# A change to a kernel

A Trainium2 kernel in raw Bass. Each change is traced through the code before it is run; then its result is given, and at the end why.

## The inputs

From the reference program:

~~~python
kernel_name = 'mk_early_fusion_embed_d2_tok_img256_r4_e0e86b'
~~~

The reference program's inputs, by name, type and shape:

~~~text
x: float32 [4, 1, 128, 512]
x_txt: int32 [4, 128]
L0_tok_W: float32 [64, 64]
L0_tok_b: float32 [64]
L0_tok_pos_embed: float32 [1, 1024, 64]
L0_txt_ple_table: float32 [32000, 512]
L0_attn_Wq: float32 [64, 64]
L0_attn_Wk: float32 [64, 64]
L0_attn_Wv: float32 [64, 64]
L0_ffn_Wq_pk: float32 [64, 512]
L0_ffn_pk_keys: float32 [2, 64, 8, 32]
L0_ffn_Wq: float32 [64, 512]
L0_ffn_keys_table: float32 [32768, 64]
L0_ffn_values_table: float32 [32768, 64]
L0_ffn_Wo: float32 [512, 64]
L1_attn_W_qkv: float32 [64, 192]
L1_attn_b_qkv: float32 [192]
L1_attn_W_proj: float32 [64, 64]
L1_attn_b_proj: float32 [64]
L1_ffn_gate_w: float32 [64, 8]
L1_ffn_gate_b: float32 [8]
L1_ffn_W1: float32 [8, 64, 128]
L1_ffn_b1: float32 [8, 128]
L1_ffn_W2: float32 [8, 128, 64]
L1_ffn_b2: float32 [8, 64]
~~~

## The kernel

This version passes the check below. Parts that the changes do not touch are left out, as marked.

~~~python
from contextlib import ExitStack
import concourse.bass as bass
from concourse import mybir
F32 = mybir.dt.float32
BF16 = mybir.dt.bfloat16
I32 = mybir.dt.int32
U32 = mybir.dt.uint32
ALU = mybir.AluOpType
ACT = mybir.ActivationFunctionType
AX = mybir.AxisListType
P = 128
BATCH, MELS, FRAMES, PATCH = 4, 128, 512, 8
D = 64
PATCHES = (MELS // PATCH) * (FRAMES // PATCH)
TEXT = 128
TOKENS = PATCHES + TEXT
NT = TOKENS // P
PT_TILES = PATCHES // P
FJ = FRAMES // PATCH
VOCAB, PLE_GROUPS, PLE_LAYER = 32000, 8, 3
HEADS, KEYS, DK, TOPK = 8, 64, 32, 16
SLOTS = KEYS * KEYS
RING = 4
EXPERTS, HID = 8, 128
EPS = 1e-5
BANK = 512
LOWEST = -3.4028234663852886e38
# ... lines 28 to 33 stand in the diff
_col = 0
for _a, _n in ROWS:
    if BLOCKS and BLOCKS[-1][2] == _n:
        BLOCKS[-1][1] += 1
# ... lines 38 to 47 stand in the diff
        def sb(name, shape, dt=F32):
            return ctx.enter_context(nc.sbuf_tensor(name, shape, dt))
        def ps(name, shape, dt=F32):
            return ctx.enter_context(nc.psum_tensor(name, shape, dt))
        def sem(name):
            return ctx.enter_context(nc.semaphore(name))
        ident = sb("ident", [P, P])
        ident_h = sb("ident_h", [P, P], BF16)
        causal = sb("causal", [P, P], BF16)
        iota_c = sb("iota_c", [P, CAND])
        head_off = sb("head_off", [P, HEADS])
        tokw = sb("tokw", [D, D])
        posb = sb("posb", [P, PT_TILES, D])
        tokb = sb("tokb", [P, D])
        w0 = sb("w0", [D, 3, D])
        wpk = sb("wpk", [D, 2 * HEADS * DK])
        keys_bd = sb("keys_bd", [P, 4, 4 * KEYS])
        wqm = sb("wqm", [D, HEADS * D])
        wo_s = sb("wo_s", [P, 4, D])
        wqkv = sb("wqkv", [D, 3 * D])
        bq = sb("bq", [D, 2])
        bq8 = sb("bq8", [D, 1])
        bv = sb("bv", [P, D])
        wproj = sb("wproj", [D, D])
        bproj = sb("bproj", [P, D])
        gw = sb("gw", [D, EXPERTS])
        gb = sb("gb", [P, EXPERTS])
        w1_s = sb("w1_s", [D, EXPERTS, HID])
        b1_s = sb("b1_s", [HID, EXPERTS])
        w2_s = sb("w2_s", [HID, EXPERTS, D])
        b2_s = sb("b2_s", [P, EXPERTS, D])
        ids_s = sb("ids_s", [P, BATCH], I32)
        ids_f = sb("ids_f", [P, 2, BATCH])
        ids_u = sb("ids_u", [P, BATCH], U32)
        text = sb("text", [P, BATCH, D])
# ... lines 83 to 102 stand in the diff
        top_v = sb("top_v", [P, 2 * HEADS, TOPK])
        top_i = sb("top_i", [P, 2 * HEADS, TOPK], U32)
        top_f = sb("top_f", [P, 2 * HEADS, TOPK])
        cand_v = sb("cand_v", [P, HEADS, CAND])
        cand_v2 = sb("cand_v2", [P, HEADS, CAND])
        cand_i = sb("cand_i", [P, HEADS, CAND])
        fin_v = sb("fin_v", [P, HEADS, TOPK])
        fin_p = sb("fin_p", [P, HEADS, TOPK], U32)
        fin_f = sb("fin_f", [P, HEADS, TOPK])
        hot = sb("hot", [P, 2 * TOPK, CAND])
        row_f = sb("row_f", [P, HEADS * TOPK])
        w_sum = sb("w_sum", [P, 2, HEADS])
# ... lines 115 to 122 stand in the diff
        q1T = sb("q1T", [D, P])
# ... lines 124 to 137 stand in the diff
        w_loaded_dve = sem("w_loaded_dve")
        keys_zeroed = sem("keys_zeroed")
# ... lines 140 to 148 left out
        patch_free = sem("patch_free")
        dve_step = sem("dve_step")
# ... lines 151 to 168 stand in the diff
        sims_copied = sem("sims_copied")
# ... lines 170 to 173 left out
        rows_landed = [sem(f"rows_landed{n}") for n in range(RING)]
# ... lines 175 to 180 stand in the diff
        headsT_ready = sem("headsT_ready")
        headsT_copied = sem("headsT_copied")
        mem_out_ready = sem("mem_out_ready")
        qkv1_ready = sem("qkv1_ready")
        qkv1_ready_dve = sem("qkv1_ready_dve")
        qk1_copied = sem("qk1_copied")
        v1_ready = sem("v1_ready")
        logits_ready = sem("logits_ready")
        logits_shifted = sem("logits_shifted")
        gate_exp = sem("gate_exp")
# ... lines 191 to 196 stand in the diff
        @block.sync
        def _(sp):
# ... lines 199 to 205 stand in the diff
            loads = [
                (tokw[:], tok_wT), (posb[:], pos.rearrange("(t p) e -> p t e", p=P)),
                (tokb[:], tok_b.partition_broadcast(P)),
                (w0[:, 0, :], wqT), (w0[:, 1, :], wkT), (w0[:, 2, :], wvT),
                (wpk[:], wq_pk), (wqm[:], wq_mem), (wo_s[:], wo.rearrange("(c p) e -> p c e", p=P)),
                (wqkv[:], w_qkv), (bq[:, 0:1], b_qkv[0:D].unsqueeze(1)), (bq[:, 1:2], b_qkv[D:2 * D].unsqueeze(1)),
                (bv[:], b_qkv[2 * D:3 * D].partition_broadcast(P)),
                (wproj[:], w_proj), (bproj[:], b_proj.partition_broadcast(P)),
                (gw[:], gate_w), (gb[:], gate_b.partition_broadcast(P)),
                (w1_s[:], w1.rearrange("e d k -> d e k")),
                (b1_s[:], b1T), (w2_s[:], w2.rearrange("e k d -> k e d")),
                (b2_s[:].rearrange("p e d -> p (e d)"), b2.rearrange("e d -> (e d)").partition_broadcast(P)),
            ]
            for dst, src in loads:
                sp.dma_start(dst, src).then_inc(const_loaded, 16)
            sp.wait_ge(const_loaded, 16 * len(loads))
            for s in (w_loaded_pe, w_loaded_act, w_loaded_dve):
                sp.sem_inc(s, 1)
            sp.wait_ge(keys_zeroed, 1)
            for p in range(2):
                for g in range(HEADS):
                    r = DK * (g % 4)
                    sp.dma_start(keys_bd[r:r + DK, 2 * p + g // 4, KEYS * (g % 4):KEYS * (g % 4) + KEYS],
                                 keysT[p, g]).then_inc(keys_loaded, 16)
# ... lines 230 to 233 left out
        def _(pool):
            def step(ins):
                ins.then_inc(pool_step, 1)
                take(pool, pool_step)
            pool.memset(keys_bd[:], 0.0).then_inc(keys_zeroed, 1)
# ... lines 239 to 249 left out
            pool.sem_inc(masks_ready, 1)
            pool.sem_inc(masks_ready_dve, 1)
# ... lines 252 to 256 left out
            with pool.Fori(0, BATCH) as _b:
                for i in range(NT):
                    take(pool, rows_chosen)
                    for g in range(HEADS):
                        take(pool, slot_free[g % RING])
                        for r in range(TOPK):
                            c = g * TOPK + r
                            pool.indirect_dma_start(
                                out=rows[:, g % RING, r, :], out_offset=None, in_=kv_table,
                                in_offset=bass.IndirectOffsetOnAxis(ap=row_i[:, i, c:c + 1], axis=0),
                            ).then_inc(rows_landed[g % RING], 16)
# ... lines 268 to 457 stand in the diff
            V = nc.vector
# ... lines 459 to 513 stand in the diff
                for a, na, nb, c in BLOCKS:
                    if na == 1:
                        o, s0, s1 = dst[:, :, c:c + nb], first[:, :, a:a + 1], second[:, :, 0:nb]
                        last = V.tensor_tensor(o, s0.broadcast_to([P, HEADS, nb]), s1, ALU.add)
                    elif nb == 1:
                        o, s0, s1 = dst[:, :, c:c + na], first[:, :, a:a + na], second[:, :, 0:1]
                        last = V.tensor_tensor(o, s0, s1.broadcast_to([P, HEADS, na]), ALU.add)
                    else:
                        o = dst[:, :, c:c + na * nb].rearrange("p g (a b) -> p g a b", b=nb)
                        s0 = first[:, :, a:a + na].unsqueeze(3).broadcast_to([P, HEADS, na, nb])
                        s1 = second[:, :, 0:nb].unsqueeze(2).broadcast_to([P, HEADS, na, nb])
                        last = V.tensor_tensor(o, s0, s1, ALU.add)
# ... lines 526 to 546 stand in the diff
                    step(V.tensor_tensor(hot[:], place.unsqueeze(2).broadcast_to([P, 2 * TOPK, CAND]),
                                         iota_c[:].unsqueeze(1).broadcast_to([P, 2 * TOPK, CAND]), ALU.is_equal))
                    hot4 = hot[:].rearrange("p (g r) c -> p g r c", g=2)
# ... lines 550 to 556 stand in the diff
                take(dve, fin_exp)
                step(V.tensor_reduce(w_sum[:, 0, :], row_w[:, i, :, :], AX.X, ALU.add))
# ... lines 559 to 564 stand in the diff
                    dve.wait_ge(rows_landed[g % RING], b * (PER_USE * (HEADS // RING) * NT) + PER_USE * use)
                    dve.sem_inc(rows_seen, 1)
                    take(dve, rows_seen)
# ... lines 568 to 617 stand in the diff
            step(V.tensor_scalar(ids_f[:, 1, :], ids_f[:, 0, :], 0.0, float(VOCAB), ALU.is_lt, ALU.mult))
            step(V.tensor_tensor(ids_f[:, 0, :], ids_f[:, 0, :], ids_f[:, 1, :], ALU.add))
            step(V.tensor_scalar(ids_f[:, 0, :], ids_f[:, 0, :], 0.0, float(VOCAB - 1), ALU.max, ALU.min))
            V.tensor_scalar(ids_u[:], ids_f[:, 0, :], float(PLE_GROUPS), float(PLE_LAYER),
                            ALU.mult, ALU.add).then_inc(text_ids_ready, 1)
            step(V.memset(gate[:, 2:8, :], -1.0))
            take(dve, w_loaded_dve)
            step(V.tensor_tensor(posb[:], posb[:], tokb[:].unsqueeze(1).broadcast_to([P, PT_TILES, D]), ALU.add))
# ... lines 626 to 652 stand in the diff
        "wq_pk": a["L0_ffn_Wq_pk"], "keysT": a["L0_ffn_pk_keys"].transpose(0, 2, 3, 1),
        "wq_mem": a["L0_ffn_Wq"],
        "kv_table": np.concatenate([a["L0_ffn_keys_table"], a["L0_ffn_values_table"]], axis=1),
        "wo": a["L0_ffn_Wo"], "w_qkv": a["L1_attn_W_qkv"], "b_qkv": a["L1_attn_b_qkv"],
        "w_proj": a["L1_attn_W_proj"], "b_proj": a["L1_attn_b_proj"],
        "gate_w": a["L1_ffn_gate_w"], "gate_b": a["L1_ffn_gate_b"],
        "w1": a["L1_ffn_W1"], "b1T": a["L1_ffn_b1"].T, "w2": a["L1_ffn_W2"], "b2": a["L1_ffn_b2"],
# ... lines 660 to 665 left out
    build(nc, out=out, **args)
    result = run_bass_kernel_spmd(nc, [arrays], core_ids=[0])
    return result.results[0]["out"]
~~~

## The check

Each version is built for the chip and then run in the instruction-level simulator with its race detector on. The run must end, and the outputs must be finite and agree with the reference within bounds. A version can fail by a data race, a semaphore race, a deadlock, NaN or inf, wrong values, a read of memory that it has not written, or a refusal by the build. The simulator fills memory that was never written with NaN and refuses most reads of bytes that still belong to an earlier tile. The race detector takes semaphore waits and drains, with what follows from them, as order. Queue order serves between TensorE's matmuls and transposes, except in the row-tile case below; on another engine it does not order a compute instruction's write after an earlier compute instruction's read, whatever the distance. It also counts as data races, when nothing orders them, two engines on one PSUM bank and 32-partition quadrant, reads included; two matmuls from different row tiles of one tiling mode into one bank and quadrant; and two Pool instructions in which different Q7 cores both read or both write the same 16 partitions, the cores being counted from each operand's start partition. A wait on an engine's compute instruction covers its earlier compute instructions. Most reads of SBUF or PSUM bytes last written under another tensor's name are refused, padding included.

## Change 1, to the kernel above

~~~diff
--- before.py
+++ after.py
@@ -28,6 +28,11 @@
 MASKED = -1e30
 PER_USE = 16 * TOPK
 RSQRT_SEED = float(0x5F3759DF)
+LEAD = 3
+ATTEND = 2
+BACK = 1 + ATTEND * HEADS + 3 + ATTEND + 5
+SELECT = ATTEND + 2 + 12
+FRONT = 3 * NT
 ROWS = [(a, TOPK // (a + 1)) for a in range(TOPK)]
 CAND = sum(n for _, n in ROWS)
 BLOCKS = []
@@ -38,10 +43,26 @@
     else:
         BLOCKS.append([_a, 1, _n, _col])
     _col += _n
+def order(*lengths):
+    spots = [((k + 0.5) / n, chain) for chain, n in enumerate(lengths) for k in range(n)]
+    return [chain for _, chain in sorted(spots)]
+def run(chains, lengths):
+    for chain in order(*lengths):
+        if chains[chain] is not None:
+            next(chains[chain])
+    for c in chains:
+        assert c is None or next(c, None) is None
+def chain_of(*chains):
+    for c in chains:
+        yield from c
+def tile_spot(j):
+    return (3 * BANK + j * P) if j < 4 else (BANK + (j - 4) * P)
+class Scratch:
+    pass
 def take(engine, sem, n=1):
     engine.wait_ge(sem, n)
     engine.sem_inc(sem, -n)
-def build(nc, x, ids, tok_wT, tok_b, pos, ple, wqT, wkT, wvT, wq_pk, keysT, wq_mem, kv_table, wo,
+def build(nc, x_in, ids, tok_wT, tok_b, pos, ple, wqT, wkT, wvT, wq_pk, keysT, wq_mem, kv_table, wo,
           w_qkv, b_qkv, w_proj, b_proj, gate_w, gate_b, w1, b1T, w2, b2, out):
     ctx = ExitStack()
     with ctx:
@@ -83,20 +104,9 @@
         h = sb("h", [P, BATCH * NT, D])
         patch = sb("patch", [P, PT_TILES, D])
         patchT = sb("patchT", [D, P])
-        st6 = sb("st6", [P, 6])
-        mv = sb("mv", [P, 2])
-        rs = sb("rs", [P, 8])
-        rsi = sb("rsi", [P, 2], I32)
-        xn = sb("xn", [P, D])
-        xnT = sb("xnT", [D, P])
         qk0 = sb("qk0", [D, 2, TOKENS])
         v0 = sb("v0", [P, NT, D])
         xn2T = sb("xn2T", [D, NT, P])
-        probs = sb("probs", [P, TOKENS])
-        probsT = sb("probsT", [P, TOKENS])
-        nmax = sb("nmax", [P, 1])
-        rsum = sb("rsum", [P, 2])
-        rinv = sb("rinv", [P, 2])
         qpkT = sb("qpkT", [P, BANK])
         sims = sb("sims", [P, 2 * HEADS, KEYS])
         sims2 = sb("sims2", [P, 2 * HEADS, KEYS])
@@ -115,8 +125,9 @@
         row_i = sb("row_i", [P, NT, HEADS * TOPK], U32)
         row_w = sb("row_w", [P, NT, HEADS, TOPK])
         rows = sb("rows", [P, RING, TOPK, 2 * D])
-        kv = sb("kv", [P, NT, 2, HEADS, D])
+        kv = sb("kv", [P, 2, HEADS, D])
         kT = sb("kT", [P, 4, TOKENS])
+        vm = sb("vm", [P, NT, HEADS * D])
         qmT = sb("qmT", [P, BANK])
         cx = sb("cx", [P, BANK])
         cxT = sb("cxT", [P, BANK])
@@ -124,14 +135,40 @@
         k1T = sb("k1T", [D, TOKENS])
         v1 = sb("v1", [P, NT, D])
         gate = sb("gate", [P, 8, EXPERTS])
+        gate_sum = sb("gate_sum", [P, 2])
         gelT = sb("gelT", [HID, EXPERTS, P])
         ysc = sb("ysc", [P, EXPERTS, D])
         ysum = sb("ysum", [P, D])
         outt = sb("outt", [P, D])
-        pS = ps("pS", [P, 3 * BANK])
-        pT = ps("pT", [P, 3 * BANK])
-        pM = ps("pM", [P, BANK])
-        pO = ps("pO", [P, BANK])
+        def scratch(n):
+            t = Scratch()
+            t.ps = ps(f"{n}_ps", [P, 4 * BANK])
+            t.O = t.ps[:, 0:BANK]
+            t.M = t.ps[:, 3 * BANK:4 * BANK]
+            t.st6 = sb(f"{n}_st6", [P, 6])
+            t.mv = sb(f"{n}_mv", [P, 2])
+            t.rs = sb(f"{n}_rs", [P, 8])
+            t.rsi = sb(f"{n}_rsi", [P, 2], I32)
+            t.xn = sb(f"{n}_xn", [P, D])
+            t.xnT = sb(f"{n}_xnT", [D, P])
+            t.probs = sb(f"{n}_probs", [P, TOKENS])
+            t.probsT = sb(f"{n}_probsT", [P, TOKENS])
+            t.nmax = sb(f"{n}_nmax", [P, 1])
+            t.rsum = sb(f"{n}_rsum", [P, 1])
+            t.rinv = sb(f"{n}_rinv", [P, 1])
+            t.xn_ready = sem(f"{n}_xn_ready")
+            t.xn_free = sem(f"{n}_xn_free")
+            t.xnT_ready = sem(f"{n}_xnT_ready")
+            t.xnT_copied = sem(f"{n}_xnT_copied")
+            t.scores_ready = sem(f"{n}_scores_ready")
+            t.negmax_ready = sem(f"{n}_negmax_ready")
+            t.probs_ready = sem(f"{n}_probs_ready")
+            t.probsT_ready = sem(f"{n}_probsT_ready")
+            t.probsT_copied = sem(f"{n}_probsT_copied")
+            t.ctx_ready = sem(f"{n}_ctx_ready")
+            t.ctx_read = sem(f"{n}_ctx_read")
+            return t
+        x, y = scratch("back"), scratch("select")
         const_loaded = sem("const_loaded")
         w_loaded_pe = sem("w_loaded_pe")
         w_loaded_act = sem("w_loaded_act")
@@ -151,18 +188,8 @@
         patchT_ready = sem("patchT_ready")
         patchT_copied = sem("patchT_copied")
         emb_ready = sem("emb_ready")
-        xn_ready = sem("xn_ready")
-        xn_free = sem("xn_free")
-        xnT_ready = sem("xnT_ready")
-        xnT_copied = sem("xnT_copied")
         qkv0_ready = sem("qkv0_ready")
         qkv0_copied = sem("qkv0_copied")
-        scores_ready = sem("scores_ready")
-        negmax_ready = sem("negmax_ready")
-        probs_ready = sem("probs_ready")
-        probsT_ready = sem("probsT_ready")
-        probsT_copied = sem("probsT_copied")
-        ctx_ready = sem("ctx_ready")
         qpk_ready = sem("qpk_ready")
         qpk_copied = sem("qpk_copied")
         sims_ready = sem("sims_ready")
@@ -175,6 +202,7 @@
         rows_seen = sem("rows_seen")
         slot_free = [sem(f"slot_free{n}") for n in range(RING)]
         kv_ready = sem("kv_ready")
+        kv_free = sem("kv_free")
         kq_ready = sem("kq_ready")
         kq_copied = sem("kq_copied")
         heads_ready = sem("heads_ready")
@@ -191,6 +219,7 @@
         hidden_ready = sem("hidden_ready")
         gelu_ready = sem("gelu_ready")
         experts_ready = sem("experts_ready")
+        experts_read = sem("experts_read")
         out_ready = sem("out_ready")
         out_stored = sem("out_stored")
         block = ctx.enter_context(nc.Block())
@@ -199,7 +228,7 @@
             sp.dma_start(ids_s[:], ids).then_inc(ids_loaded, 16)
             def load_patches(b):
                 for m in range(MELS // PATCH):
-                    src = x[b, 0, m * PATCH:(m + 1) * PATCH, :].rearrange("p (j f) -> j p f", f=PATCH)
+                    src = x_in[b, 0, m * PATCH:(m + 1) * PATCH, :].rearrange("p (j f) -> j p f", f=PATCH)
                     dst = patch[FJ * (m % 2):FJ * (m % 2) + FJ, m // 2, :].rearrange("j (p f) -> j p f", f=PATCH)
                     sp.dma_start(dst, src).then_inc(patch_loaded, 16)
             load_patches(0)
@@ -268,190 +297,245 @@
         @block.tensor
         def _(pe):
             mm = nc.tensor.matmul
-            def transpose_xn():
-                take(pe, xn_ready)
-                nc.tensor.transpose(pM[0:D, 0:P], xn[:], ident[:]).then_inc(xnT_ready, 1)
-                take(pe, xnT_copied)
-                pe.sem_inc(xn_free, 1)
-            def attend(heads):
-                def scores(q, k, _v, n, masked):
-                    for c in range(0, n * P, BANK):
-                        e = min(c + BANK, n * P)
-                        diag = masked and e == n * P
-                        last = mm(pS[:, c:e], q, k[:, c:e], start=True, stop=not diag)
-                        if diag:
-                            last = mm(pS[:, e - P:e], ident_h[:], causal[:], start=False, stop=True)
-                    last.then_inc(scores_ready, 1)
-                scores(*heads[0])
-                for m, (_q, _k, v, n, _) in enumerate(heads):
-                    take(pe, probs_ready)
-                    for j in range(n):
-                        last = nc.tensor.transpose(pT[:, j * P:(j + 1) * P], probs[:, j * P:(j + 1) * P], ident[:])
-                    last.then_inc(probsT_ready, 1)
-                    if m + 1 < len(heads):
-                        scores(*heads[m + 1])
-                    take(pe, probsT_copied)
-                    for j in range(n):
-                        last = mm((pO, pM)[m % 2][:, 0:D], probsT[:, j * P:(j + 1) * P], v(j),
-                                  start=(j == 0), stop=(j == n - 1))
-                    last.then_inc(ctx_ready, 1)
+            def transpose_xn(t):
+                take(pe, t.xn_ready)
+                nc.tensor.transpose(t.M[0:D, 0:P], t.xn[:], ident[:]).then_inc(t.xnT_ready, 1)
+                take(pe, t.xnT_copied)
+                pe.sem_inc(t.xn_free, 1)
+            def attend(t, q, k, v, n, masked):
+                for c in range(0, n * P, BANK):
+                    e = min(c + BANK, n * P)
+                    diag = masked and e == n * P
+                    last = mm(t.ps[:, c:e], q, k[:, c:e], start=True, stop=not diag)
+                    if diag:
+                        last = mm(t.ps[:, e - P:e], ident_h[:], causal[:], start=False, stop=True)
+                last.then_inc(t.scores_ready, 1)
+                yield
+                take(pe, t.probs_ready)
+                for j0 in range(0, n, 4):
+                    for j in range(j0, min(j0 + 4, n)):
+                        o = tile_spot(j)
+                        last = nc.tensor.transpose(t.ps[:, o:o + P], t.probs[:, j * P:(j + 1) * P], ident[:])
+                    last.then_inc(t.probsT_ready, 1)
+                for j0 in range(0, n, 4):
+                    take(pe, t.probsT_copied)
+                    for j in range(j0, min(j0 + 4, n)):
+                        last = mm(t.O[:, 0:D], t.probsT[:, j * P:(j + 1) * P], v(j), start=(j == 0), stop=(j == n - 1))
+                last.then_inc(t.ctx_ready, 1)
+                yield
             def front():
                 for i in range(NT):
                     if i < PT_TILES:
                         if i == 0:
                             take(pe, patch_loaded, 16 * (MELS // PATCH))
-                        nc.tensor.transpose(pM[0:D, 0:P], patch[:, i, :], ident[:]).then_inc(patchT_ready, 1)
+                        nc.tensor.transpose(y.M[0:D, 0:P], patch[:, i, :], ident[:]).then_inc(patchT_ready, 1)
                         take(pe, patchT_copied)
-                        mm(pO[:, 0:D], patchT[:], tokw[:], start=True, stop=True).then_inc(emb_ready, 1)
-                    transpose_xn()
-                    mm(pM[0:D, 0:P], w0[:, 0, :], xnT[:], start=True, stop=True)
-                    mm(pM[0:D, P:2 * P], w0[:, 1, :], xnT[:], start=True, stop=True)
-                    mm(pM[:, 2 * P:2 * P + D], xnT[:], w0[:, 2, :], start=True, stop=True).then_inc(qkv0_ready, 1)
+                        mm(y.O[:, 0:D], patchT[:], tokw[:], start=True, stop=True).then_inc(emb_ready, 1)
+                        if i == PT_TILES - 1:
+                            pe.sem_inc(patch_free, 1)
+                    yield
+                    yield
+                    transpose_xn(y)
+                    mm(y.M[0:D, 0:P], w0[:, 0, :], y.xnT[:], start=True, stop=True)
+                    mm(y.M[0:D, P:2 * P], w0[:, 1, :], y.xnT[:], start=True, stop=True)
+                    mm(y.M[:, 2 * P:2 * P + D], y.xnT[:], w0[:, 2, :], start=True, stop=True).then_inc(qkv0_ready, 1)
                     take(pe, qkv0_copied)
-                pe.sem_inc(patch_free, 1)
+                    yield
             def select(i):
-                attend([(qk0[:, 0, i * P:(i + 1) * P], qk0[:, 1, :], lambda j: v0[:, j, :], NT, False)])
-                transpose_xn()
+                yield from attend(y, qk0[:, 0, i * P:(i + 1) * P], qk0[:, 1, :], lambda j: v0[:, j, :], NT, False)
+                yield
+                transpose_xn(y)
                 for c in range(4):
-                    last = mm(pM[:, c * P:(c + 1) * P], wpk[:, c * P:(c + 1) * P], xn2T[:, i, :], start=True, stop=True)
+                    last = mm(y.M[:, c * P:(c + 1) * P], wpk[:, c * P:(c + 1) * P], xn2T[:, i, :], start=True, stop=True)
                 last.then_inc(qpk_ready, 1)
                 take(pe, qpk_copied)
                 for c in range(4):
-                    last = mm(pS[:, c * 256:(c + 1) * 256], qpkT[:, c * P:(c + 1) * P], keys_bd[:, c, :],
+                    last = mm(y.ps[:, c * 256:(c + 1) * 256], qpkT[:, c * P:(c + 1) * P], keys_bd[:, c, :],
                               start=True, stop=True)
                 last.then_inc(sims_ready, 1)
+                yield
                 take(pe, sims_seen)
+                for _ in range(12):
+                    yield
             def back(i):
                 take(pe, kv_ready)
                 for c in range(4):
-                    nc.tensor.transpose(pT[:, c * P:(c + 1) * P], kv[:, i, 0, 2 * c:2 * c + 2, :].rearrange("p g d -> p (g d)"), ident[:])
+                    nc.tensor.transpose(x.O[:, c * P:(c + 1) * P], kv[:, 0, 2 * c:2 * c + 2, :].rearrange(
+                        "p g d -> p (g d)"), ident[:])
                 for c in range(4):
-                    last = mm(pM[:, c * P:(c + 1) * P], wqm[:, c * P:(c + 1) * P], xn2T[:, i, :], start=True, stop=True)
+                    last = mm(x.M[:, c * P:(c + 1) * P], wqm[:, c * P:(c + 1) * P], xn2T[:, i, :], start=True, stop=True)
                 last.then_inc(kq_ready, 1)
                 take(pe, kq_copied)
-                heads = []
+                yield
                 for g in range(HEADS):
                     r = D * (g % 2)
-                    heads.append((qmT[r:r + D, (g // 2) * P:(g // 2 + 1) * P], kT[r:r + D, g // 2, :],
-                                  lambda j, g=g: kv[:, j, 1, g, :], i + 1, True))
-                attend(heads)
-                take(pe, heads_ready)
+                    yield from attend(x, qmT[r:r + D, (g // 2) * P:(g // 2 + 1) * P], kT[r:r + D, g // 2, :],
+                                      lambda j, g=g: vm[:, j, g * D:(g + 1) * D], i + 1, True)
+                    take(pe, x.ctx_read)
                 for c in range(4):
-                    last = nc.tensor.transpose(pM[:, c * P:(c + 1) * P], cx[:, c * P:(c + 1) * P], ident[:])
+                    last = nc.tensor.transpose(x.M[:, c * P:(c + 1) * P], cx[:, c * P:(c + 1) * P], ident[:])
                 last.then_inc(headsT_ready, 1)
                 take(pe, headsT_copied)
                 for c in range(4):
-                    last = mm(pO[:, 0:D], cxT[:, c * P:(c + 1) * P], wo_s[:, c, :], start=(c == 0), stop=(c == 3))
+                    last = mm(x.O[:, 0:D], cxT[:, c * P:(c + 1) * P], wo_s[:, c, :], start=(c == 0), stop=(c == 3))
                 last.then_inc(mem_out_ready, 1)
-                transpose_xn()
-                mm(pM[0:D, 0:P], wqkv[:, 0:D], xnT[:], start=True, stop=True)
-                mm(pM[0:D, P:2 * P], wqkv[:, D:2 * D], xnT[:], start=True, stop=True).then_inc(qkv1_ready, 1)
-                mm(pO[:, 0:D], xnT[:], wqkv[:, 2 * D:3 * D], start=True, stop=True)\
-                    .then_inc(qkv1_ready_dve, 1)
+                yield
+                yield
+                transpose_xn(x)
+                mm(x.M[0:D, 0:P], wqkv[:, 0:D], x.xnT[:], start=True, stop=True)
+                mm(x.M[0:D, P:2 * P], wqkv[:, D:2 * D], x.xnT[:], start=True, stop=True).then_inc(qkv1_ready, 1)
+                mm(x.O[:, 0:D], x.xnT[:], wqkv[:, 2 * D:3 * D], start=True, stop=True).then_inc(qkv1_ready_dve, 1)
                 take(pe, qk1_copied)
                 take(pe, v1_ready)
-                attend([(q1T[:], k1T[:], lambda j: v1[:, j, :], i + 1, True)])
-                take(pe, heads_ready)
-                nc.tensor.transpose(pM[0:D, 0:P], cx[:, 0:D], ident[:]).then_inc(headsT_ready, 1)
+                yield
+                yield from attend(x, q1T[:], k1T[:], lambda j: v1[:, j, :], i + 1, True)
+                take(pe, x.ctx_read)
+                nc.tensor.transpose(x.M[0:D, 0:P], cx[:, 0:D], ident[:]).then_inc(headsT_ready, 1)
                 take(pe, headsT_copied)
-                mm(pO[:, 0:D], cxT[0:D, 0:P], wproj[:], start=True, stop=True).then_inc(mem_out_ready, 1)
-                transpose_xn()
-                mm(pM[:, 0:EXPERTS], xnT[:], gw[:], start=True, stop=True).then_inc(logits_ready, 1)
+                mm(x.O[:, 0:D], cxT[0:D, 0:P], wproj[:], start=True, stop=True).then_inc(mem_out_ready, 1)
+                yield
+                yield
+                transpose_xn(x)
+                mm(x.M[:, 0:EXPERTS], x.xnT[:], gw[:], start=True, stop=True).then_inc(logits_ready, 1)
                 for e in range(EXPERTS):
-                    last = mm(pS[:, e * P:(e + 1) * P], w1_s[:, e, :], xnT[:], start=True, stop=True)
+                    last = mm(x.ps[:, BANK + e * P:BANK + (e + 1) * P], w1_s[:, e, :], x.xnT[:], start=True, stop=True)
                 last.then_inc(hidden_ready, 1)
+                yield
                 take(pe, gelu_ready)
                 for e in range(EXPERTS):
-                    last = mm(pO[:, e * D:(e + 1) * D], gelT[:, e, :], w2_s[:, e, :], start=True, stop=True)
+                    last = mm(x.O[:, e * D:(e + 1) * D], gelT[:, e, :], w2_s[:, e, :], start=True, stop=True)
                 last.then_inc(experts_ready, 1)
+                yield
+                take(pe, experts_read)
+                yield
             take(pe, masks_ready)
             take(pe, w_loaded_pe)
-            front()
+            for _ in front():
+                pass
             pe.wait_ge(keys_loaded, 16 * 2 * HEADS)
+            for i in range(LEAD):
+                for _ in select(i):
+                    pass
+            with pe.Fori(0, BATCH - 1):
+                for i in range(NT):
+                    if i + LEAD < NT:
+                        run((back(i), None, select(i + LEAD)), (BACK, HEADS, SELECT))
+                    elif i + LEAD == NT:
+                        run((back(i), None, chain_of(front(), select(0))), (BACK, HEADS, FRONT + SELECT))
+                    else:
+                        run((back(i), None, select(i + LEAD - NT)), (BACK, HEADS, SELECT))
             for i in range(NT):
-                select(i)
-            with pe.Fori(0, BATCH - 1):
-                front()
-                for i in range(NT):
-                    back(i)
-                    select(i)
-            for i in range(NT):
-                back(i)
+                if i + LEAD < NT:
+                    run((back(i), None, select(i + LEAD)), (BACK, HEADS, SELECT))
+                elif i < NT - 1:
+                    run((back(i), None), (BACK, HEADS))
+                else:
+                    run((back(i),), (BACK,))
         @block.scalar
         def _(act):
             def copy(dst, src, done, scale=1.0):
                 nc.scalar.activation(dst, src, ACT.Copy, scale=scale).then_inc(done, 1)
-            def copy_xnT(dst):
-                take(act, xnT_ready)
-                copy(dst, pM[0:D, 0:P], xnT_copied)
-            def attend(lengths):
-                for m, n in enumerate(lengths):
-                    take(act, negmax_ready)
-                    nc.scalar.activation(probs[:, 0:n * P], pS[:, 0:n * P], ACT.Exp, bias=nmax[:],
-                                         accum_out=rsum[:, m % 2:m % 2 + 1]).then_inc(probs_ready, 1)
-                    take(act, probsT_ready)
-                    copy(probsT[:, 0:n * P], pT[:, 0:n * P], probsT_copied)
+            def copy_xnT(t, dst):
+                take(act, t.xnT_ready)
+                copy(dst, t.M[0:D, 0:P], t.xnT_copied)
+            def attend(t, n):
+                yield
+                take(act, t.negmax_ready)
+                nc.scalar.activation(t.probs[:, 0:n * P], t.ps[:, 0:n * P], ACT.Exp, bias=t.nmax[:],
+                                     accum_out=t.rsum[:]).then_inc(t.probs_ready, 1)
+                for j in range(0, n, 4):
+                    take(act, t.probsT_ready)
+                    o, m = tile_spot(j), min(4, n - j) * P
+                    copy(t.probsT[:, j * P:j * P + m], t.ps[:, o:o + m], t.probsT_copied)
+                yield
             def front():
                 for i in range(NT):
                     if i < PT_TILES:
                         take(act, patchT_ready)
-                        copy(patchT[:], pM[0:D, 0:P], patchT_copied)
-                    copy_xnT(xnT[:])
+                        copy(patchT[:], y.M[0:D, 0:P], patchT_copied)
+                    yield
+                    yield
+                    copy_xnT(y, y.xnT[:])
                     take(act, qkv0_ready)
                     nc.scalar.activation(qk0[:, :, i * P:(i + 1) * P],
-                                         pM[0:D, 0:2 * P].rearrange("d (w t) -> d w t", w=2), ACT.Copy)
-                    copy(v0[:, i, :], pM[:, 2 * P:2 * P + D], qkv0_copied)
+                                         y.M[0:D, 0:2 * P].rearrange("d (w t) -> d w t", w=2), ACT.Copy)
+                    copy(v0[:, i, :], y.M[:, 2 * P:2 * P + D], qkv0_copied)
+                    yield
             def select(i):
-                attend([NT])
-                copy_xnT(xn2T[:, i, :])
+                yield from attend(y, NT)
+                yield
+                copy_xnT(y, xn2T[:, i, :])
                 take(act, qpk_ready)
-                copy(qpkT[:], pM[:], qpk_copied)
+                copy(qpkT[:], y.M, qpk_copied)
                 take(act, sims_ready)
-                copy(sims[:].rearrange("p g k -> p (g k)"), pS[:, 0:2 * HEADS * KEYS], sims_copied)
+                copy(sims[:].rearrange("p g k -> p (g k)"), y.ps[:, 0:2 * HEADS * KEYS], sims_copied)
+                yield
+                for _ in range(11):
+                    yield
                 take(act, fin_ready)
                 nc.scalar.activation(row_w[:, i, :, :], fin_v[:], ACT.Exp).then_inc(fin_exp, 1)
-            def store(b, i):
-                take(act, out_ready)
-                act.dma_start(out[b, i * P:(i + 1) * P, :], outt[:]).then_inc(out_stored, 16)
+                yield
             def back(b, i):
                 take(act, kq_ready)
                 nc.scalar.activation(kT[:, :, i * P:(i + 1) * P],
-                                     pT[:, 0:4 * P].rearrange("p (c t) -> p c t", c=4), ACT.Copy)
-                copy(qmT[:], pM[:], kq_copied, scale=D ** -0.5)
-                attend([i + 1] * HEADS)
+                                     x.O.rearrange("p (c t) -> p c t", c=4), ACT.Copy)
+                copy(vm[:, i, :], kv[:, 1, :, :].rearrange("p g d -> p (g d)"), kv_free)
+                copy(qmT[:], x.M, kq_copied, scale=D ** -0.5)
+                yield
+                for g in range(HEADS):
+                    yield from attend(x, i + 1)
                 take(act, headsT_ready)
-                copy(cxT[:], pM[:], headsT_copied)
-                copy_xnT(xnT[:])
+                copy(cxT[:], x.M, headsT_copied)
+                yield
+                yield
+                copy_xnT(x, x.xnT[:])
                 take(act, qkv1_ready)
-                nc.scalar.activation(q1T[:], pM[0:D, 0:P], ACT.Identity, bias=bq8[:], scale=D ** -0.5)
-                nc.scalar.activation(k1T[:, i * P:(i + 1) * P], pM[0:D, P:2 * P], ACT.Identity,
+                nc.scalar.activation(q1T[:], x.M[0:D, 0:P], ACT.Identity, bias=bq8[:], scale=D ** -0.5)
+                nc.scalar.activation(k1T[:, i * P:(i + 1) * P], x.M[0:D, P:2 * P], ACT.Identity,
                                      bias=bq[:, 1:2]).then_inc(qk1_copied, 1)
-                attend([i + 1])
+                yield
+                yield from attend(x, i + 1)
                 take(act, headsT_ready)
-                copy(cxT[0:D, 0:P], pM[0:D, 0:P], headsT_copied)
-                copy_xnT(xnT[:])
+                copy(cxT[0:D, 0:P], x.M[0:D, 0:P], headsT_copied)
+                yield
+                yield
+                copy_xnT(x, x.xnT[:])
                 take(act, logits_shifted)
                 nc.scalar.activation(gate[:, 1, :], gate[:, 0, :], ACT.Exp,
-                                     accum_out=w_sum[:, 1, 0:1]).then_inc(gate_exp, 1)
+                                     accum_out=gate_sum[:, 0:1]).then_inc(gate_exp, 1)
+                yield
                 take(act, hidden_ready)
                 for e in range(EXPERTS):
-                    last = nc.scalar.activation(gelT[:, e, :], pS[:, e * P:(e + 1) * P], ACT.Gelu,
+                    last = nc.scalar.activation(gelT[:, e, :], x.ps[:, BANK + e * P:BANK + (e + 1) * P], ACT.Gelu,
                                                 bias=b1_s[:, e:e + 1])
                 last.then_inc(gelu_ready, 1)
-                store(b, i)
+                yield
+                take(act, out_ready)
+                act.dma_start(out[b, i * P:(i + 1) * P, :], outt[:]).then_inc(out_stored, 16)
+                yield
             take(act, w_loaded_act)
             nc.scalar.activation(bq8[:], bq[:, 0:1], ACT.Copy, scale=D ** -0.5).then_inc(bq8_ready, 1)
             take(act, bq8_ready)
-            front()
+            for _ in front():
+                pass
+            for i in range(LEAD):
+                for _ in select(i):
+                    pass
+            with act.Fori(0, BATCH - 1) as b:
+                for i in range(NT):
+                    if i + LEAD < NT:
+                        run((back(b, i), None, select(i + LEAD)), (BACK, HEADS, SELECT))
+                    elif i + LEAD == NT:
+                        run((back(b, i), None, chain_of(front(), select(0))), (BACK, HEADS, FRONT + SELECT))
+                    else:
+                        run((back(b, i), None, select(i + LEAD - NT)), (BACK, HEADS, SELECT))
             for i in range(NT):
-                select(i)
-            with act.Fori(0, BATCH - 1) as b:
-                front()
-                for i in range(NT):
-                    back(b, i)
-                    select(i)
-            for i in range(NT):
-                back(BATCH - 1, i)
+                if i + LEAD < NT:
+                    run((back(BATCH - 1, i), None, select(i + LEAD)), (BACK, HEADS, SELECT))
+                elif i < NT - 1:
+                    run((back(BATCH - 1, i), None), (BACK, HEADS))
+                else:
+                    run((back(BATCH - 1, i),), (BACK,))
             act.wait_ge(out_stored, 16)
         @block.vector
         def _(dve):
@@ -459,55 +543,55 @@
             def step(ins):
                 ins.then_inc(dve_step, 1)
                 take(dve, dve_step)
-            def layer_norm(src):
-                step(V.bn_stats(st6[:], src))
-                step(V.bn_aggr(mv[:], st6[:]))
-                step(V.tensor_scalar(rs[:, 0:1], mv[:, 1:2], EPS, None, ALU.add))
+            def layer_norm(t, src):
+                rs = t.rs
+                step(V.bn_stats(t.st6[:], src))
+                step(V.bn_aggr(t.mv[:], t.st6[:]))
+                step(V.tensor_scalar(rs[:, 0:1], t.mv[:, 1:2], EPS, None, ALU.add))
                 V.tensor_scalar(rs[:, 1:2], rs[:, 0:1], 0.5, None, ALU.mult)
-                step(V.tensor_scalar(rsi[:, 0:1], rs[:, 0:1].bitcast(I32), 1, None, ALU.logical_shift_right))
-                step(V.tensor_scalar(rs[:, 2:3].bitcast(I32), rsi[:, 0:1], -1.0, RSQRT_SEED, ALU.mult, ALU.add))
-                y = 2
+                step(V.tensor_scalar(t.rsi[:, 0:1], rs[:, 0:1].bitcast(I32), 1, None, ALU.logical_shift_right))
+                step(V.tensor_scalar(rs[:, 2:3].bitcast(I32), t.rsi[:, 0:1], -1.0, RSQRT_SEED, ALU.mult, ALU.add))
+                r = 2
                 for _ in range(3):
-                    step(V.scalar_tensor_tensor(rs[:, 4:5], rs[:, y:y + 1], rs[:, 1:2], rs[:, y:y + 1],
+                    step(V.scalar_tensor_tensor(rs[:, 4:5], rs[:, r:r + 1], rs[:, 1:2], rs[:, r:r + 1],
                                                 ALU.mult, ALU.mult))
-                    step(V.scalar_tensor_tensor(rs[:, 5 - y:6 - y], rs[:, 4:5], 1.5, rs[:, y:y + 1],
+                    step(V.scalar_tensor_tensor(rs[:, 5 - r:6 - r], rs[:, 4:5], 1.5, rs[:, r:r + 1],
                                                 ALU.subtract, ALU.mult, reverse0=True))
-                    y = 5 - y
-                take(dve, xn_free)
-                V.tensor_scalar(xn[:], src, mv[:, 0:1], rs[:, y:y + 1], ALU.subtract, ALU.mult).then_inc(xn_ready, 1)
-            def row_max(n):
-                take(dve, scores_ready)
-                V.tensor_reduce(nmax[:], pS[:, 0:n * P], AX.X, ALU.max, negate=True).then_inc(negmax_ready, 1)
-            def attend(lengths, finish):
-                row_max(lengths[0])
-                for m in range(len(lengths)):
-                    if m + 1 < len(lengths):
-                        row_max(lengths[m + 1])
-                    take(dve, ctx_ready)
-                    o = m % 2
-                    step(V.reciprocal(rinv[:, o:o + 1], rsum[:, o:o + 1]))
-                    finish(m, (pO, pM)[o][:, 0:D], rinv[:, o:o + 1])
+                    r = 5 - r
+                take(dve, t.xn_free)
+                V.tensor_scalar(t.xn[:], src, t.mv[:, 0:1], rs[:, r:r + 1], ALU.subtract, ALU.mult)\
+                 .then_inc(t.xn_ready, 1)
+            def attend(t, n):
+                take(dve, t.scores_ready)
+                V.tensor_reduce(t.nmax[:], t.ps[:, 0:n * P], AX.X, ALU.max, negate=True).then_inc(t.negmax_ready, 1)
+                yield
+                yield
+                take(dve, t.ctx_ready)
+                step(V.reciprocal(t.rinv[:], t.rsum[:]))
             def front(b):
                 for i in range(NT):
                     hs = h[:, b * NT + i, :]
+                    yield
                     if i < PT_TILES:
                         take(dve, emb_ready)
-                        step(V.tensor_tensor(hs, pO[:, 0:D], posb[:, i, :], ALU.add))
+                        step(V.tensor_tensor(hs, y.O[:, 0:D], posb[:, i, :], ALU.add))
                     else:
                         step(V.tensor_copy(hs, text[:, b, :]))
-                    layer_norm(hs)
+                    layer_norm(y, hs)
+                    yield
+                    yield
             def top16(values, spare, best, where, groups):
-                for g in range(groups):
+                for g in groups:
                     last = V.max(best[:, g, 0:8], values[:, g, :])
                 step(last)
-                for g in range(groups):
+                for g in groups:
                     V.max_index(where[:, g, 0:8], best[:, g, 0:8], values[:, g, :])
                     last = V.match_replace(spare[:, g, :], best[:, g, 0:8], values[:, g, :], LOWEST)
                 step(last)
-                for g in range(groups):
+                for g in groups:
                     last = V.max(best[:, g, 8:16], spare[:, g, :])
                 step(last)
-                for g in range(groups):
+                for g in groups:
                     last = V.max_index(where[:, g, 8:16], best[:, g, 8:16], spare[:, g, :])
                 step(last)
             def pair_up(dst, first, second):
@@ -526,21 +610,27 @@
                 return last
             def select(b, i):
                 hs = h[:, b * NT + i, :]
-                def residual(_m, o, inv):
-                    step(V.tensor_scalar(rinv[:, 1:2], inv, D ** -0.5, None, ALU.mult))
-                    step(V.scalar_tensor_tensor(hs, o, rinv[:, 1:2], hs, ALU.mult, ALU.add))
-                attend([NT], residual)
-                layer_norm(hs)
+                yield from attend(y, NT)
+                step(V.tensor_scalar(y.rinv[:], y.rinv[:], D ** -0.5, None, ALU.mult))
+                step(V.scalar_tensor_tensor(hs, y.O[:, 0:D], y.rinv[:], hs, ALU.mult, ALU.add))
+                layer_norm(y, hs)
+                yield
+                yield
                 take(dve, sims_copied)
                 dve.sem_inc(sims_seen, 1)
-                top16(sims, sims2, top_v, top_i, 2 * HEADS)
+                for g in range(0, 2 * HEADS, 4):
+                    top16(sims, sims2, top_v, top_i, range(g, g + 4))
+                    yield
                 step(V.tensor_copy(top_f[:], top_i[:]))
                 V.tensor_tensor(top_f[:, 0:HEADS, :], top_f[:, 0:HEADS, :],
                                 head_off[:].unsqueeze(2).broadcast_to([P, HEADS, TOPK]), ALU.add)
                 step(V.tensor_scalar(top_f[:, HEADS:, :], top_f[:, HEADS:, :], float(KEYS), None, ALU.mult))
                 pair_up(cand_i, top_f[:, 0:HEADS, :], top_f[:, HEADS:, :])
                 step(pair_up(cand_v, top_v[:, 0:HEADS, :], top_v[:, HEADS:, :]))
-                top16(cand_v, cand_v2, fin_v, fin_p, HEADS)
+                yield
+                for g in range(0, HEADS, 4):
+                    top16(cand_v, cand_v2, fin_v, fin_p, range(g, g + 4))
+                    yield
                 step(V.tensor_copy(fin_f[:], fin_p[:]))
                 for g in range(0, HEADS, 2):
                     place = fin_f[:, g:g + 2, :].rearrange("p g r -> p (g r)")
@@ -550,7 +640,10 @@
                     step(V.tensor_tensor(hot4, hot4, cand_i[:, g:g + 2, :].unsqueeze(2)
                                          .broadcast_to([P, 2, TOPK, CAND]), ALU.mult))
                     step(V.tensor_reduce(row_f[:, g * TOPK:(g + 2) * TOPK], hot[:], AX.X, ALU.add))
+                    if g < HEADS - 2:
+                        yield
                 V.tensor_copy(row_i[:, i, :], row_f[:]).then_inc(rows_chosen, 1)
+                yield
                 step(V.tensor_copy(w_sum[:, 0, :], fin_v[:, :, 0]))
                 V.tensor_tensor(fin_v[:], fin_v[:], w_sum[:, 0, :].unsqueeze(2).broadcast_to([P, HEADS, TOPK]),
                                 ALU.subtract).then_inc(fin_ready, 1)
@@ -559,6 +652,7 @@
                 step(V.reciprocal(w_sum[:, 1, :], w_sum[:, 0, :]))
                 step(V.tensor_tensor(row_w[:, i, :, :], row_w[:, i, :, :],
                                      w_sum[:, 1, :].unsqueeze(2).broadcast_to([P, HEADS, TOPK]), ALU.mult))
+                yield
             def gather(b, i):
                 for g in range(HEADS):
                     use = (HEADS // RING) * i + g // RING + 1
@@ -568,50 +662,61 @@
                     slot = rows[:, g % RING, :, :]
                     step(V.tensor_tensor(slot, slot,
                                          row_w[:, i, g, :].unsqueeze(2).broadcast_to([P, TOPK, 2 * D]), ALU.mult))
-                    step(V.tensor_reduce(kv[:, i, :, g, :], slot.rearrange("p r (w d) -> p w d r", w=2), AX.X, ALU.add))
+                    if g == 0:
+                        take(dve, kv_free)
+                    step(V.tensor_reduce(kv[:, :, g, :], slot.rearrange("p r (w d) -> p w d r", w=2), AX.X, ALU.add))
                     dve.sem_inc(slot_free[g % RING], 1)
-                dve.sem_inc(kv_ready, 1)
+                    if g == HEADS - 1:
+                        dve.sem_inc(kv_ready, 1)
+                    yield
             def back(b, i):
                 hs = h[:, b * NT + i, :]
-                def keep(m, o, inv):
-                    last = V.tensor_scalar(cx[:, m * D:(m + 1) * D], o, inv, None, ALU.mult)
-                    if m == HEADS - 1:
-                        last.then_inc(heads_ready, 1)
-                attend([i + 1] * HEADS, keep)
+                yield
+                for g in range(HEADS):
+                    yield from attend(x, i + 1)
+                    V.tensor_scalar(cx[:, g * D:(g + 1) * D], x.O[:, 0:D], x.rinv[:], None, ALU.mult)\
+                     .then_inc(x.ctx_read, 1)
+                yield
                 take(dve, mem_out_ready)
-                step(V.tensor_tensor(hs, pO[:, 0:D], hs, ALU.add))
-                layer_norm(hs)
+                step(V.tensor_tensor(hs, x.O[:, 0:D], hs, ALU.add))
+                layer_norm(x, hs)
+                yield
                 take(dve, qkv1_ready_dve)
-                V.tensor_tensor(v1[:, i, :], pO[:, 0:D], bv[:], ALU.add).then_inc(v1_ready, 1)
-                def keep1(_m, o, inv):
-                    V.tensor_scalar(cx[:, 0:D], o, inv, None, ALU.mult).then_inc(heads_ready, 1)
-                attend([i + 1], keep1)
+                V.tensor_tensor(v1[:, i, :], x.O[:, 0:D], bv[:], ALU.add).then_inc(v1_ready, 1)
+                yield
+                yield from attend(x, i + 1)
+                V.tensor_scalar(cx[:, 0:D], x.O[:, 0:D], x.rinv[:], None, ALU.mult).then_inc(x.ctx_read, 1)
+                yield
                 step(V.tensor_tensor(hs, hs, bproj[:], ALU.add))
                 take(dve, mem_out_ready)
-                step(V.tensor_tensor(hs, pO[:, 0:D], hs, ALU.add))
-                layer_norm(hs)
+                step(V.tensor_tensor(hs, x.O[:, 0:D], hs, ALU.add))
+                layer_norm(x, hs)
+                yield
                 take(dve, logits_ready)
-                step(V.tensor_tensor(gate[:, 0, :], pM[:, 0:EXPERTS], gb[:], ALU.add))
-                step(V.tensor_reduce(rs[:, 6:7], gate[:, 0, :], AX.X, ALU.max))
-                V.tensor_scalar(gate[:, 0, :], gate[:, 0, :], rs[:, 6:7], None, ALU.subtract)\
+                step(V.tensor_tensor(gate[:, 0, :], x.M[:, 0:EXPERTS], gb[:], ALU.add))
+                step(V.tensor_reduce(gate_sum[:, 1:2], gate[:, 0, :], AX.X, ALU.max))
+                V.tensor_scalar(gate[:, 0, :], gate[:, 0, :], gate_sum[:, 1:2], None, ALU.subtract)\
                  .then_inc(logits_shifted, 1)
+                yield
                 take(dve, gate_exp)
-                step(V.reciprocal(rs[:, 6:7], w_sum[:, 1, 0:1]))
-                step(V.tensor_scalar(gate[:, 2, :], gate[:, 1, :], rs[:, 6:7], None, ALU.mult))
+                step(V.reciprocal(gate_sum[:, 1:2], gate_sum[:, 0:1]))
+                step(V.tensor_scalar(gate[:, 2, :], gate[:, 1, :], gate_sum[:, 1:2], None, ALU.mult))
                 step(V.max(gate[:, 4, :], gate[:, 2, :]))
                 step(V.tensor_copy(gate[:, 5, 0:2], gate[:, 4, 0:2]))
                 probs16 = gate[:, 2:4, :].rearrange("p a e -> p (a e)")
                 rest16 = gate[:, 6:8, :].rearrange("p a e -> p (a e)")
                 step(V.match_replace(rest16, gate[:, 5, :], probs16, 0.0))
                 step(V.tensor_tensor(gate[:, 4, :], gate[:, 2, :], gate[:, 6, :], ALU.subtract))
+                yield
                 take(dve, experts_ready)
-                y = pO[:].rearrange("p (e d) -> p e d", d=D)
-                step(V.tensor_tensor(ysc[:], y, b2_s[:], ALU.add))
+                step(V.tensor_tensor(ysc[:], x.O.rearrange("p (e d) -> p e d", d=D), b2_s[:], ALU.add))
+                dve.sem_inc(experts_read, 1)
                 step(V.tensor_tensor(ysc[:], ysc[:], gate[:, 4, :].unsqueeze(2).broadcast_to([P, EXPERTS, D]),
                                      ALU.mult))
                 step(V.tensor_reduce(ysum[:], ysc[:].rearrange("p e d -> p d e"), AX.X, ALU.add))
                 take(dve, out_stored, 16)
                 V.tensor_tensor(outt[:], hs, ysum[:], ALU.add).then_inc(out_ready, 1)
+                yield
             take(dve, masks_ready_dve)
             dve.wait_ge(ids_loaded, 16)
             step(V.tensor_copy(ids_f[:, 0, :], ids_s[:]))
@@ -626,27 +731,42 @@
             for g in range(RING):
                 dve.sem_inc(slot_free[g], 1)
             dve.sem_inc(out_stored, 16)
-            dve.sem_inc(xn_free, 1)
+            for free in (x.xn_free, y.xn_free, kv_free):
+                dve.sem_inc(free, 1)
             dve.wait_ge(text_loaded, 16 * BATCH)
-            front(0)
+            for _ in front(0):
+                pass
+            for i in range(LEAD):
+                for _ in select(0, i):
+                    pass
+            for _ in gather(0, 0):
+                pass
+            with dve.Fori(0, BATCH - 1) as b:
+                for i in range(NT):
+                    if i + LEAD < NT:
+                        run((back(b, i), gather(b, i + 1), select(b, i + LEAD)), (BACK, HEADS, SELECT))
+                    elif i + LEAD == NT:
+                        run((back(b, i), gather(b, i + 1), chain_of(front(b + 1), select(b + 1, 0))),
+                            (BACK, HEADS, FRONT + SELECT))
+                    elif i + 1 < NT:
+                        run((back(b, i), gather(b, i + 1), select(b + 1, i + LEAD - NT)), (BACK, HEADS, SELECT))
+                    else:
+                        run((back(b, i), gather(b + 1, 0), select(b + 1, i + LEAD - NT)), (BACK, HEADS, SELECT))
+            b = BATCH - 1
             for i in range(NT):
-                select(0, i)
-            with dve.Fori(0, BATCH - 1) as b:
-                front(b + 1)
-                for i in range(NT):
-                    gather(b, i)
-                    back(b, i)
-                    select(b + 1, i)
-            for i in range(NT):
-                gather(BATCH - 1, i)
-                back(BATCH - 1, i)
+                if i + LEAD < NT:
+                    run((back(b, i), gather(b, i + 1), select(b, i + LEAD)), (BACK, HEADS, SELECT))
+                elif i < NT - 1:
+                    run((back(b, i), gather(b, i + 1)), (BACK, HEADS))
+                else:
+                    run((back(b, i),), (BACK,))
 def kernel(**inputs):
     import numpy as np
     import concourse.bacc as bacc
     from concourse.bass_utils import run_bass_kernel_spmd
     a = {k: np.asarray(v) for k, v in inputs.items()}
     arrays = {
-        "x": a["x"], "ids": a["x_txt"].T,
+        "x_in": a["x"], "ids": a["x_txt"].T,
         "tok_wT": a["L0_tok_W"].T, "tok_b": a["L0_tok_b"], "pos": a["L0_tok_pos_embed"][0],
         "ple": a["L0_txt_ple_table"].reshape(VOCAB * PLE_GROUPS, D),
         "wqT": a["L0_attn_Wq"].T, "wkT": a["L0_attn_Wk"].T, "wvT": a["L0_attn_Wv"].T,
~~~

### Trace

1. The hunks, in order.
 - Constants: NT = 9, LEAD = 3, BACK = 1+16+3+2+5 = 27, SELECT = 16, FRONT = 27. Helpers `order`, `run`, `chain_of`, `tile_spot`; `x` becomes `x_in`.
 - SBUF: single work tensors go; `kv` loses its tile dimension; `vm` and `gate_sum` are new; `scratch` makes sets x ("back") and y ("select") with 4 PSUM banks and 11 semaphores each.
 - Semaphores: `kv_free`, `experts_read` and per-set `ctx_read` are new.
 - PE, ACT, DVE: bodies become generators, merged by `run`; `patch_free` moves to tile 7; transposed probabilities go through `tile_spot` in groups of four; `top16` works on group ranges; `rs[:, 6:7]` and `w_sum` in the gate become `gate_sum`.

2. Space. PSUM: 2 × 4 × 2 KiB = 16 KiB, all eight banks. SBUF: `kv` falls from 36,864 B to 4,096 B, `vm` adds 18,432 B, and the second set adds about 10,068 B plus padding. The sum shrinks by roughly 4 KB. Semaphores grow by about 13.

3. Do the generators yield as often as `run` asks?
 - PE `back`: 1, sixteen from heads, 2 after `mem_out_ready`, 1 after `v1_ready`, 2 attend, 2, then 1, 1, 1 = 27.
 - ACT `back`: 1+16+2+1+2+2+1+1+1 = 27.
 - DVE `back`: 1+16+1+1+1+2+1+1+1+1+1 = 27.
 - `select`: PE 2+1+1+12 = 16; ACT 2+1+1+11+1 = 16; DVE 2+2+4+1+2+3+1+1 = 16.
 - `front`: 3 per tile on each engine, 27. `gather`: 8.
 
 The final `next(c, None) is None` therefore holds everywhere.

4. Can the merged queues deadlock? All three engines use the same lengths per iteration, with None holding the gather's place, so chain order is identical. Same-spot dependencies, if acyclic, and earlier-spot ones are then safe.
 - Heads: PE spot 1 scores, DVE spot 1 max, ACT spot 2 exp, PE spot 2 context, DVE spot 3 `ctx_ready` then `ctx_read`, PE spot 3 takes `ctx_read` before the next scores. DVE increments `ctx_read` before it waits for the new `scores_ready`, so spot 3 resolves.
 - Spots 17 to 26: headsT 17, residual 18, qkv 19, attend 20 to 22, residual 23, logits 24, gelu and experts 25, `experts_read` and store 26. Each wait points to the same spot, acyclically, or an earlier one.
 - Select: sims at 3, DVE takes them at 4, PE takes `sims_seen` at 4; rows chosen at 14, `fin_ready` and `fin_exp` at 15.
 - Front tile: patch at 3i, DVE at 3i+1, xn and qkv at 3i+2.

5. Gather. DVE spends tile (0,0) before the loop, 27 in the loop, 8 at the end: 36, matching Pool's 4·9. `gather(b, i + 1)` needs `select(b,i+1)`, finished two iterations earlier; tile (b+1,0), gathered at i = 8, was selected at i = 6. Wait targets follow the same formula with b+1 for the last one. `take(dve, kv_free)` lies at fraction 0.0625, while ACT's `copy(vm[:, i, :], ...)` lies at back spot 0, fraction 0.0185. No cycle forms.

6. `kv` reused as one slot: can DVE overwrite it while it is read? PE's transposes precede the `kq_ready` increment, ACT takes that, and the `vm` copy increments `kv_free`. Both readers are therefore ahead of DVE's first reduce. The initial `sem_inc` serves tile 0. PE reads `vm` after `take(pe, kq_copied)`, whose copy follows the `vm` copy on ACT.

7. PSUM in attend, n = 9. Scores fill columns 0..1151, banks 0 to 2. Transposes: j 0..3 at 1536.. (bank 3), j 4..7 at 512..1023 (bank 1), j 8 at 1024 (bank 2), all after `probs_ready`, which follows both DVE's max and ACT's exp. While ACT copies bank 3, PE writes bank 1, then 2; context goes to bank 0. No two engines meet on one bank. In `back` the next scores follow all three `probsT_copied` takes and `ctx_read`; in `select` they follow the three takes and `xn_ready`. For n = 1, bank 0 scores, bank 3 transpose, one count on each side. The Trainium skill's collision rule is by bank and quadrant, and these stay apart.

8. `probsT_ready` may stand at 2 or 3. Can a wait meet the wrong increment? All come from PE, whose matmuls, by the Trainium skill's tensor engine page, complete in program order; ACT consumes one per group and copies in that order. `probsT_copied` runs the other way on ACT's strict FIFO.

9. Row tiles. Odd heads contract over partitions 64..127 and even heads over 0..63, into x banks 0 to 2. Between two heads PE takes `probs_ready`, `probsT_copied` and `ctx_read`, so scores of head g are complete before head g+1 writes there. The y chain writes other banks.

10. Other bank reuse.
 - x.O: mem_out is read by DVE in a stepped add before `xn_ready`, then v1 is guarded by `v1_ready`; experts write it after `gelu_ready`, and `experts_read` precedes the next back's transposes.
 - x.M: logits are read under `step` before DVE's `experts_read`.
 - Hidden uses 512..1535, banks 1 and 2, while DVE reads bank 3.
 - y: emb in bank 0 is read before `xn_ready`; sims in banks 0 and 1 are drained before `take(pe, sims_seen)`.

11. Cross-batch overlap. At i = 6 `front(b+1)` rewrites `qk0` and `v0`; the last reader, `select(b,8)`, ran at i = 5, and ACT writes after PE's later `qkv0_ready`. `select(b+1, i-6)` writes `xn2T`, `row_i` and `row_w` slot i-6, while back uses slot i and gather slot i+1 (slot 0 at i = 8, filled at i = 6). Pool's index reads of the old slot precede the landings DVE awaited. `h` rows of b and b+1 are disjoint.

12. SBUF hazards on one engine. `mv` and `rs` read by the unstepped `xn` write: front tile 8 has no `emb_ready`, but `step(V.tensor_copy(hs, ...))` covers that read before `bn_aggr`. `rinv`: the reader increments `ctx_read`, and the next `ctx_ready` follows from it. `sims` is refilled only after the next `xn_ready`, later than all of `top16`. `w_sum` is no longer shared with the gate, and `gate_sum[:, 0:1]` is written by ACT before `take(dve, gate_exp)`.

13. `patch_free` after tile 7 follows `patchT_copied`, hence all patch transposes; it still fires once per batch. The SP loop that takes it is left out. `top16` per range keeps its four steps; `best`, `where` and `spare` of different groups are disjoint.

14. Weighing. No fault was found. The riskiest new access is the single-slot `kv` rewritten during `back(i)`, closed by `if g == 0: take(dve, kv_free)`; next is `x.O` reuse, closed by `take(pe, x.ctx_read)` and `take(pe, experts_read)`. The forecast is that the version passes.

Verdict before the run: it passes the check (chance of passing: 88 in 100).

### Result

The version passed the check.

## Why change 1 passed

A near version failed with a data race:

~~~text
PsumBankConflict: PSUM bank conflict (core 0): DVE READ(back_ps) and the earlier PE WRITE(back_ps) both use PSUM bank 0, partitions 0-31, and nothing orders them: the earlier instruction is PE instruction #252 and engine DVE is only synchronized with PE instructions through #248.
Prior Instruction I-4327 :  PE Matmult out=[dt.float32@back_ps_set+384:[[2048, 128], [1, 128]]] in=[dt.float32@ident_set:[[128, 128], [1, 128]], dt.float32@kv_set+384:[[1024, 128], [1, 128]]] start_tensor_calc=True stop_tensor_calc=True is_transpose=True tile_size=(128, 128) tile_position=(0, 0) 
[cut]
~~~

From that version to this one:

~~~diff
--- before.py
+++ after.py
@@ -220,4 +220,5 @@
         gelu_ready = sem("gelu_ready")
         experts_ready = sem("experts_ready")
+        experts_read = sem("experts_read")
         out_ready = sem("out_ready")
         out_stored = sem("out_stored")
@@ -406,4 +407,5 @@
                 last.then_inc(experts_ready, 1)
                 yield
+                take(pe, experts_read)
                 yield
             take(pe, masks_ready)
@@ -709,4 +711,5 @@
                 take(dve, experts_ready)
                 step(V.tensor_tensor(ysc[:], x.O.rearrange("p (e d) -> p e d", d=D), b2_s[:], ALU.add))
+                dve.sem_inc(experts_read, 1)
                 step(V.tensor_tensor(ysc[:], ysc[:], gate[:, 4, :].unsqueeze(2).broadcast_to([P, EXPERTS, D]),
                                      ALU.mult))
~~~

The easiest place to break is bank 0 of `x.ps` at the seam between two `back` calls. DVE's last read there is `step(V.tensor_tensor(ysc[:], x.O.rearrange(...), b2_s[:], ALU.add))` at spot 26. PE's next write there is the four `kv` transposes into `x.O`. Except at i = 6 in the loop, where `front`'s first segment comes first with waits of its own, PE's only other wait in front of them is `take(pe, kv_ready)`. DVE raises that semaphore in the last `gather` segment, at fraction 7.5/8 = 0.9375, before the expert read at 26.5/27 = 0.981, so it does not cover the read.

`dve.sem_inc(experts_read, 1)` follows the stepped read, and `take(pe, experts_read)` ends PE's `back`; together they order the two.

The near version lacks just this pair. Its message names a DVE read of `back_ps` and PE instruction #252, the `kv_set+384` transpose (c = 3) into `back_ps_set+384`, bank 0. DVE was synchronized with PE only through #248, which is four before #252 and so likely the last expert matmul. The printed text cuts off the DVE instruction; the expert add is the likely one.

The deciding rule, stated by the message and by the Trainium skill's PSUM page, is that two engines may not use one bank and quadrant unordered, even at different columns.

On a chip. No chip run of this version is shown, and a pass in the simulator leaves that open.

The trace in hindsight. The forecast was right. Step 10 decided it: "`experts_read` precedes the next back's transposes" is the pair that the near version lacks. Step 14 ranked that reuse second, behind single-slot `kv`, whose `kv_free` order also holds as step 6 says.

Step 2 is false in one number: "Semaphores grow by about 13". Two sets of 11 plus `kv_free` and `experts_read` make 24, ten old ones go, so the growth is 14.

The yield counts of 27, 16 and 27, the 36 gathers and the fractions 0.0625 and 0.0185 recount correctly. Step 13 left SP's `patch_free` loop open, as its lines are omitted; the pass settles that for the simulator.

To carry over. When straight-line phases become interleaved chains that reuse a PSUM bank in the next trip, check that the bank's last reader signals the next writer after the read. A semaphore that the same engine raised earlier in the interleaving, as `kv_ready` here, does not cover it.
